# A change to a kernel

A Trainium2 kernel in raw Bass. Each change is traced through the code before it is run; then its result is given, and at the end why.

## The inputs

The reference program's inputs, by name, type and shape:

~~~text
L0_attn_x: float32 [2, 1024, 512]
L0_attn_Wq: float32 [16, 32, 32]
L0_attn_Wdkv: float32 [16, 128, 32]
L0_attn_Wuk: float32 [16, 128, 32]
L0_attn_Wuv: float32 [16, 128, 32]
L0_attn_ln_g: float32 [16, 128]
L0_attn_ln_b: float32 [16, 128]
L0_attn_Wo_h: float32 [16, 32, 32]
L0_attn_Wo: float32 [512, 512]
L0_attn_bo: float32 [512]
L0_ffn_w_gate: float32 [512, 8]
L0_ffn_wi_0: float32 [8, 512, 256]
L0_ffn_wi_1: float32 [8, 512, 256]
L0_ffn_wo: float32 [8, 256, 512]
L0_c: float32 [2, 512]
L0_wmod: float32 [512, 3072]
L1_attn_Wqkv: float32 [512, 1536]
L1_attn_bqkv: float32 [1536]
L1_attn_Wo: float32 [512, 512]
L1_attn_bo: float32 [512]
L1_ffn_W1: float32 [2048, 512]
L1_ffn_W2: float32 [512, 2048]
L1_ffn_W3: float32 [2048, 512]
L1_c: float32 [2, 512]
L1_wmod: float32 [512, 3072]
~~~

## The kernel

This version passes the check below. Parts that the changes do not touch are left out, as marked.

~~~python
from contextlib import ExitStack
import concourse.bass as bass
import numpy as np
from concourse import mybir
P = 128
B, S, D = 2, 1024, 512
TOK = B * S
NT = TOK // P
KC = D // P
H, HD, LAT = 16, 32, 128
HG = P // HD
QB = S // P
QC = 512
NH = S // QC
E, M = 8, 256
F = 2048
FC = F // P
# ... lines 18 to 28 left out
RUN = P // FC
# ... lines 30 to 33 left out
def constant_table():
# ... lines 35 to 39 left out
    while had.shape[0] < P:
        if had.shape[0] == FC:
# ... lines 42 to 58 left out
class Modulation:
    SLOTS = 8
    def __init__(self, t, sem):
# ... lines 62 to 64 left out
        self.rows = [t.at(f"mod_rows{layer}", [P, 6, D], F32, (32, 144)[layer]) for layer in range(2)]
# ... lines 66 to 74 left out
        self.s_ev, self.s_tr, self.s_chain, self.s_out = (
# ... lines 76 to 83 left out
def modulation(nc, t, m, psum, layer, prefetch=None):
    wide, sel = m.wide, m.sel
    cT, sT, t1, t2, masks, ring, s_w, rows, pick = m.cT, m.sT, m.t1, m.t2, m.masks, m.ring, m.s_w, m.rows[layer], m.pick
    s_const, s_c, s_silu, s_pick, s_ps = m.s_const, m.s_c, m.s_silu, m.s_pick, m.s_ps
    s_ev, s_tr, s_out = m.s_ev[layer], m.s_tr[layer], m.s_out[layer]
# ... lines 89 to 91 left out
    with nc.Block() as block:
        if layer == 0:
            @block.sync
            def _(sp):
                sp.dma_start(t.const[:, :], t.d_const[:, 0:C_NEG]).then_inc(s_const, 16)
                sp.dma_start(masks[:, :], t.d_const[:, C_NEG:C_TRI]).then_inc(s_const, 16)
                for l in range(2):
                    for b in range(B):
                        src = t.d_c[l][b, :].rearrange("(k p) -> p k", p=P)
                        sp.dma_start(cT[:, l, :, b], src, allow_slow_non_contiguous=True).then_inc(s_c, 16)
                m.load(nc, sp, t, 0)
                prefetch(sp)
                m.load(nc, sp, t, 1)
            @block.scalar
            def _(act):
                act.wait_ge(s_c, 64)
                nc.scalar.activation(sT[:, :], cT[:, :, :, :].rearrange("p l k b -> p (l k b)"),
                                     ACT.Silu).then_inc(s_silu, 1)
        @block.vector
        def _(dve):
# ... lines 112 to 128 left out
            for s in range(6):
                dve.wait_ge(s_ps, 6 * layer + s + 1)
                nc.vector.tensor_copy(rows[:, s, :], psum[s % 2][:, :]).then_inc(s_ev, 1)
# ... lines 132 to 146 left out
        def _(pe):
            if layer == 0:
                pe.wait_ge(s_pick, 1)
            for s in range(6):
                n = 6 * layer + s
                pe.wait_ge(s_w[n % SLOTS], 16 * (n // SLOTS + 1))
                if s >= 2:
                    pe.wait_ge(s_ev, s - 1)
                for k in range(KC):
                    mm = nc.tensor.matmul(psum[s % 2][HD * k:HD * (k + 1), :], wide[:, layer * KC + k, :],
                                          ring[n % SLOTS][:, k, :], start=True, stop=True)
                mm.then_inc(s_ps, 1)
            for n in range(2 * B):
                s = GATES[n // B]
                pe.wait_ge(s_ev, s + 1)
                nc.tensor.matmul(SPREAD[n][:, :], pick[:, n % B, :], rows[:, s, :],
                                 start=True, stop=True).then_inc(s_tr, 1)
            for i, s in enumerate(COLS):
                for j in range(KC):
                    at = (i * KC + j) * B
                    mm = nc.tensor.matmul(TURNED[:, at:at + B], rows[:, s, j * P:(j + 1) * P], pick[:, :, 0],
                                          start=True, stop=True)
            mm.then_inc(s_tr, 1)
# ... lines 170 to 185 left out
def latent_weights(nc, t, lat, sem, psum):
# ... lines 187 to 198 left out
    with nc.Block() as block:
        @block.tensor
        def _(pe):
            pe.wait_ge(s_w, 16 * 7)
            nc.tensor.matmul(psum[0][:, :], t.avg[:, :], W["dkv"][:, :], start=True, stop=True).then_inc(s_pe, 1)
            pe.wait_ge(s_dve, 1)
            for g in range(KC):
                c = slice(g * P, (g + 1) * P)
                nc.tensor.matmul(psum[1][:, c], wc[:, c], wc[:, c], start=True, stop=True)
                for i, (n, m) in enumerate(pairs):
                    nc.tensor.matmul(psum[2 + i][:, c], W[n][:, c], wg[:, c], start=True, stop=True)
                    nc.tensor.transpose(psum[4 + i][:, c], nat[m][:, c], t.ident)
                    mm = nc.tensor.matmul(psum[6][:, (i * KC + g) * HG:(i * KC + g + 1) * HG], W[n][:, c],
                                          lnb[:, g * HG:(g + 1) * HG], start=True, stop=True)
            mm.then_inc(s_pe, 1)
            pe.wait_ge(s_dve, 2)
            for i, (n, m) in enumerate(pairs):
                for g in range(KC):
                    c = slice(g * P, (g + 1) * P)
                    nc.tensor.matmul(psum[2 + i][:, c], mt[n][:, c], bdt[m][:, c], start=True, stop=True)
                    mm = nc.tensor.matmul(psum[7][:, i * KC + g:i * KC + g + 1], bdt[m][:, c],
                                          col[n][:, g:g + 1], start=True, stop=True)
            mm.then_inc(s_pe, 1)
        @block.vector
        def _(dve):
# ... lines 224 to 241 left out
            for i, (n, m) in enumerate(pairs):
                nc.vector.tensor_tensor(blk4(mt[n][:, :]), blk4(psum[2 + i][:, :]), blk, ALU.mult)
                nc.vector.tensor_copy(bdt[m][:, :], psum[4 + i][:, :])
                part = psum[6][:, i * KC * HG:(i + 1) * KC * HG].rearrange("p (g a) -> p g a", a=HG)
                link(nc.vector.tensor_tensor(own[:, :, :], part,
# ... lines 247 to 249 left out
            nc.vector.memset(own[:, 0, 0:1], 0.0).then_inc(s_dve, 1)
            dve.wait_ge(s_pe, 3)
            scale = float(LAT) ** -0.5
            link(nc.vector.tensor_scalar(t.bd_k[:, :], psum[2][:, :], scale, None, ALU.mult))
            link(nc.vector.tensor_copy(t.bd_v[:, :], psum[3][:, :]))
            link(nc.vector.tensor_scalar(t.kb[:, :], psum[7][:, 0:KC], scale, None, ALU.mult))
            link(nc.vector.tensor_copy(t.vb[:, :], psum[7][:, KC:2 * KC]))
def layer_norm(nc, ctx, t, sem, psum, x, h, layer, half, name, loaded=None, save=None, tmp=128, prefetch=None, stats_done=False, saved=None, prepare=None, mixer=None):
    xn = [t.at(f"{name}_xn{i}", [P, 4, D], F32, tmp + 8 * i) for i in range(2)]
    stats = t.stats
    mv = t.at(f"{name}_mv", [P, NT, 2], F32, tmp + 17)
    std = t.at(f"{name}_std", [P, NT], F32, tmp + 18)
    s_chain, s_var, s_std, s_xn, s_tr, s_ev, s_sv = (
        sem(f"{name}_{n}") for n in ("chain", "var", "std", "xn", "tr", "ev", "sv"))
    GR = NT // 4
    with nc.Block() as block:
        @block.sync
        def _(sp):
            if prefetch is not None:
# ... lines 269 to 279 stand in the diff
            if loaded is not None:
                dve.wait_ge(loaded, 16 * GR)
            if not stats_done:
                for i in range(NT):
                    ins = nc.vector.bn_stats(stats[:, i, :], x[:, i, :])
                link(ins)
            for i in range(NT):
                ins = nc.vector.bn_aggr(mv[:, i, :], stats[:, i, :])
            link(ins)
            nc.vector.tensor_scalar(std[:, :], mv[:, :, 1], EPS, None, ALU.add).then_inc(s_var, 1)
            dve.wait_ge(s_std, 1)
            link(nc.vector.reciprocal(std[:, :], std[:, :]))
            for g in range(GR):
                if g >= 2:
                    dve.wait_ge(s_tr, g - 1)
                for i in range(4):
                    n = 4 * g + i
                    ins = nc.vector.tensor_scalar(xn[g % 2][:, i, :], x[:, n, :], mv[:, n, 0:1], std[:, n:n + 1],
                                                  ALU.subtract, ALU.mult)
                ins.then_inc(s_xn, 1)
            if prepare is not None:
                prepare.low(nc.vector, 0)
# ... lines 302 to 313 stand in the diff
                    for i in range(4):
# ... lines 315 to 324 stand in the diff
            nc.scalar.activation(std[:, :], std[:, :], ACT.Sqrt).then_inc(s_std, 1)
# ... lines 326 to 333 stand in the diff
                for k in range(KC):
                    at = k * B + b
                    dst = h[:, b, k, (g % NH) * QC:(g % NH + 1) * QC] if half == 0 else h[:, g, k, :]
# ... lines 337 to 345 stand in the diff
    turned = [t.at(f"lat_turned{i}", [P, QC], F32, 140 + 2 * i) for i in range(2)]
    tmp = [t.at(f"lat_tmp{i}", [P, QC], F32, 144 + 2 * i) for i in range(2)]
    rt = t.at("lat_rt", [P, B * KC, QB, HG], F32, 148)
    s_y, s_prod, s_vt, s_rt, s_rtd, s_wide, s_turn, s_rb, s_kraw, s_mul, s_add, s_v, s_vev = (
        sem(f"lkv_{n}") for n in ("y", "prod", "vt", "rt", "rtd", "wide", "turn", "rb", "kraw", "mul", "add", "v",
                                  "vev"))
    N = B * KC * NH
    SUB = QC // P
    VT, PY = psum[0], psum[4:8]
    PT, PK, PV = psum[1:3], psum[3:5], psum[5:8]
    def place(n):
        i, c = divmod(n, NH)
        b, g = divmod(i, KC)
        return i, c, b, g
    with nc.Block() as block:
        @block.tensor
        def _(pe):
            def variance(n):
                i, c, _, _ = place(n)
# ... lines 365 to 443 left out
        def _(act):
            act.wait_ge(s_rt, 1)
            nc.scalar.activation(rt[:, :, :, :], rt[:, :, :, :], ACT.Sqrt).then_inc(s_rtd, 1)
            for n in range(N):
                act.wait_ge(s_turn, n + 1)
                if n >= 2:
                    act.wait_ge(s_mul, n - 1)
                nc.scalar.activation(turned[n % 2][:, :], PT[n % 2][:, :], ACT.Copy).then_inc(s_rb, 1)
                i, c, _, g = place(n)
                act.wait_ge(s_mul, n + 1)
                nc.scalar.activation(k_all[:, i, c * QC:(c + 1) * QC], tmp[n % 2][:, :], ACT.Identity,
                                     bias=t.kb[:, g:g + 1]).then_inc(s_add, 1)
class QkvLoads:
# ... lines 457 to 460 left out
    def load(self, sp, t):
        for part in range(3):
            sp.dma_start(self.w[:, part, :, :],
                         t.d_Wqkv.rearrange("(k p) n -> p k n", p=P)[:, :, part * D:(part + 1) * D]
                         ).then_inc(self.s_w, 16)
        sp.dma_start(self.bias[:, :], t.d_bqkv.rearrange("(c p) -> p c", p=P),
                     allow_slow_non_contiguous=True).then_inc(self.s_w, 16)
def project_qkv(nc, t, ld, sem, psum, h, q_all, k_all, v_all, mixer):
    w, bias, s_w = ld.w, ld.bias, ld.s_w
    w_lo = t.at("qkv_wlo", [P, 3, KC, D], FR, 128)
    w_hi = t.at("qkv_whi", [P, 3, KC, D], FR, 152)
    h_lo = t.at("qkv_hlo", [P, B, KC, S], FR, 32)
    under_q = t.at("qkv_hhi", [P, B, KC, S], FR, 0)
    s_whi, s_wlo, s_hhi, s_hlo, s_ps, s_ev, s_vb = (
        sem(f"qkv_{n}") for n in ("whi", "wlo", "hhi", "hlo", "ps", "ev", "vb"))
    GR = B * NH
    OUTS = 2 * KC + QC // P
    parts = [(i % 2, i // 2) for i in range(2 * KC)]
    def here(x, T):
        return x[:, T // NH, :, (T % NH) * QC:(T % NH + 1) * QC]
# ... lines 481 to 488 stand in the diff
                for o in range(OUTS):
                    n = T * OUTS + o
                    if T == 0 and o in (0, 1, 2 * KC):
# ... lines 492 to 497 stand in the diff
                                part, g = parts[o]
                                left, right = a[:, part, k, g * P:(g + 1) * P], z[:, k, :]
                            else:
                                at = (o - 2 * KC) * P
                                left, right = z[:, k, at:at + P], a[:, 2, k, :]
                            mm = nc.tensor.matmul(psum[n % 8][:, :], left, right,
                                                  start=(k == 0 and r == 0), stop=(k == KC - 1 and r == 2))
                    mm.then_inc(s_ps, 1)
        @block.scalar
        def _(act):
            act.wait_ge(s_w, 64)
            for T in range(GR):
                if T == GR - 1:
                    act.wait_ge(s_ps, OUTS)
                elif T:
                    act.wait_ge(s_ps, (T - 1) * OUTS + 1)
                nc.scalar.activation(high(T), here(h, T), ACT.Copy).then_inc(s_hhi, 1)
                if T == 0:
                    for part in range(3):
                        nc.scalar.activation(w_hi[:, part, :, :], w[:, part, :, :], ACT.Copy).then_inc(s_whi, 1)
        @block.vector
        def _(dve):
            def low(T):
                dve.wait_ge(s_hhi, T + 1)
                nc.vector.tensor_tensor(here(h_lo, T), here(h, T), high(T).bitcast(F32),
                                        ALU.subtract).then_inc(s_hlo, 1)
            def low_weights(part):
                dve.wait_ge(s_whi, part + 1)
# ... lines 526 to 533 stand in the diff
                b, c = divmod(T, NH)
                for o in range(OUTS):
                    n = T * OUTS + o
                    dve.wait_ge(s_ps, n + 1)
                    if o < 2 * KC:
                        part, g = parts[o]
                        nc.vector.tensor_scalar((q_all, k_all)[part][:, b * KC + g, c * QC:(c + 1) * QC],
                                                psum[n % 8][:, :], bias[:, part * KC + g:part * KC + g + 1],
                                                scale if part == 0 else 1.0, ALU.add, ALU.mult).then_inc(s_ev, 1)
                    else:
                        if n == 2 * KC:
                            dve.wait_ge(mixer.s_st, 16 * FC)
                        nc.vector.tensor_copy(v_all[:, b * KC:(b + 1) * KC, c * 4 + o - 2 * KC, :],
                                              psum[n % 8][:, :].rearrange("p (g c) -> p g c", g=KC)
                                              ).then_inc(s_ev, 1)
                    if o == 2 and T + 1 < GR:
                        low(T + 1)
HP = 2
STEPS = [(c, tb) for c in range(NH) for tb in range(4 * c + 4)]
# ... lines 553 to 578 left out
def attention(nc, ctx, t, sem, psum, q_all, k_all, v_all, stack_at, name, o_lo, o_hi, ld):
# ... lines 580 to 598 left out
    PIECE = QC // CUT
    ORDER = ring_order(2 * NI - 1)
    PLACE = {what: j for j, what in enumerate(ORDER)}
    def bank(n, what):
# ... lines 603 to 605 left out
    with nc.Block() as block:
        @block.sync
        def _(sp):
            def stack(i, p):
                sp.wait_ge(s_split, i * 6 + 6)
                for r, (x, y) in enumerate(((qh, kh), (qh, kl), (ql, kh))):
                    for part, to in ((x, qs[p]), (y, ks[p])):
                        for a in range(HP):
                            src = part[64 * p + HD * a:64 * p + HD * a + HD, :].bitcast(F32)
# ... lines 615 to 638 left out
        def _(pool):
# ... lines 640 to 645 left out
            def low(i, x, hi, lo, c):
                pool.wait_ge(s_split, i * 6 + 2)
                held()
                part = slice(c * QC, (c + 1) * QC)
                nc.gpsimd.tensor_tensor(lo[:, part], x[:, i, part], hi[:, part].bitcast(F32),
# ... lines 651 to 659 left out
            def low_part(i, c):
                pool.wait_ge(s_ohi, i * NH + c + 1)
                part = slice(c * QC, (c + 1) * QC)
                nc.gpsimd.tensor_tensor(o_lo[:, i, part], q_all[:, i, part], o_hi[:, i, part].bitcast(F32),
# ... lines 664 to 708 left out
        def _(pe):
# ... lines 710 to 717 left out
            def score1(n, u):
# ... lines 719 to 722 left out
                nc.tensor.matmul(bank(n, u)[:, 0:cols], qs[n % 2][0:3 * HD, a, q * P:(q + 1) * P],
                                 ks[n % 2][0:3 * HD, a, c * QC:c * QC + cols], start=True, stop=True).then_inc(s_s1, 1)
            def turn(n, hf):
                pe.wait_ge(s_nm, 2 * n + hf + 1)
                bank_free(n, f"turn{hf}")
                for q in range(4):
                    mm = nc.tensor.transpose(bank(n, f"turn{hf}")[:, q * P:(q + 1) * P],
# ... lines 730 to 755 left out
            def item(i, p, prev, nxt):
                n = 2 * i + p
                for h in range(PAIRS):
# ... lines 759 to 767 left out
                    if nxt is not None and AHEAD[h] and not AHEAD[h - 1]:
# ... lines 769 to 773 left out
                    if nxt is not None and h == TURN_NEXT:
                        turn(n + 1, 0)
                    for s in (2 * h - LAG, 2 * h + 1 - LAG):
                        if s >= 0:
                            pv(i, p, s)
                        elif prev is not None:
# ... lines 780 to 795 left out
        def _(act):
            def rows(i, p, hf):
                act.wait_ge(s_mt, item_base(i, p, 2) + hf + 1)
                for a in range(HP):
                    ins = nc.scalar.activation(qs[p][3 * HD:P, a, hf * QC:(hf + 1) * QC],
                                               bank(2 * i + p, f"turn{hf}")[64 + HD * a:64 + HD * a + HD, :], ACT.Copy)
                ins.then_inc(s_row, 1)
            def store(i, p, c):
                act.wait_ge(s_pv, item_base(i, p, NSTEP) + (4, 12)[c])
                if c == 0 and not (isinstance(i, int) and i == 0):
                    act.wait_ge(s_res[p], i * 64)
                nc.scalar.activation(res[p][:, c * QC:(c + 1) * QC], POD[c][:, :], ACT.Copy).then_inc(s_od, 1)
            def high_part(i, c):
                act.wait_ge(s_div, (i * NH + c + 1) * CUT)
                part = slice(c * QC, (c + 1) * QC)
                nc.scalar.activation(o_hi[:, i, part], q_all[:, i, part], ACT.Copy).then_inc(s_ohi, 1)
            def item(i, p, prev, nxt):
                for s, (c, tb) in enumerate(STEPS):
# ... lines 814 to 818 left out
                    if s >= PTS or prev is not None:
# ... lines 820 to 825 left out
                    if s == 1 and prev is not None:
                        store(*prev, 1)
                    if s == 2 * TURN_OWN + 1:
                        rows(i, p, 1)
                    if s == 3 + LAG:
                        store(i, p, 0)
                    if nxt is not None and s == 2 * TURN_NEXT + 1:
                        rows(*nxt, 0)
            for x, hi in ((q_all, qh), (k_all, kh)):
                nc.scalar.activation(hi[:, :], x[:, 0, :], ACT.Copy).then_inc(s_split, 1)
            rows(0, 0, 0)
# ... lines 837 to 843 left out
            store(NI - 1, 1, 1)
# ... lines 845 to 849 left out
        def _(dve):
            def maxima(i, p, u0, u1):
                units = S1_UNITS[0] + S1_UNITS[1]
                for u in range(u0, u1):
# ... lines 854 to 856 left out
                    here = bank(2 * i + p, u)[:, 0:n]
# ... lines 858 to 882 left out
            def share(i, c):
                for p in range(2):
                    dve.wait_ge(s_res[p], (i + 1) * 64)
                for u in range(CUT):
                    part = slice(c * QC + u * PIECE, c * QC + (u + 1) * PIECE)
                    nc.vector.reciprocal(k_all[:, i, part], k_all[:, i, part]).then_inc(s_inv, 1)
                for u in range(CUT):
                    part = slice(c * QC + u * PIECE, c * QC + (u + 1) * PIECE)
                    dve.wait_ge(s_inv, (i * NH + c) * CUT + u + 1)
                    nc.vector.tensor_tensor(q_all[:, i, part], q_all[:, i, part], k_all[:, i, part],
                                            ALU.mult).then_inc(s_div, 1)
            dve.wait_ge(s_split, 2)
            for x, hi, lo in ((q_all, qh, ql), (k_all, kh, kl)):
                for c in range(2):
                    part = slice(c * QC, (c + 1) * QC)
                    nc.vector.tensor_tensor(lo[:, part], x[:, 0, part], hi[:, part].bitcast(F32),
# ... lines 899 to 903 left out
            def body(i, last):
                for it, nxt in (((i, 0), (i, 1)), ((i, 1), None if last else (i + 1, 0))):
# ... lines 906 to 910 left out
                    if nxt is not None:
# ... lines 912 to 921 left out
            part = slice(QC, 2 * QC)
            nc.vector.tensor_tensor(o_lo[:, NI - 1, part], q_all[:, NI - 1, part], o_hi[:, NI - 1, part].bitcast(F32),
                                    ALU.subtract).then_inc(s_olo, 1)
class ProjectionLoads:
# ... lines 926 to 937 left out
    def high(self, act):
        act.wait_ge(self.s_w, 16)
        act.activation(self.wo_hi[:, :, :], self.wo[:, :, :], ACT.Copy).then_inc(self.s_whi, 1)
# ... lines 941 to 944 left out
def output_projection(nc, ctx, t, sem, psum, o_lo, o_hi, ld, layer, name, prefetch=None, late=None, late_load=None):
# ... lines 946 to 953 left out
    with nc.Block() as block:
        @block.sync
        def _(sp):
            sp.dma_start(bo[:, :], ld.d_bo.rearrange("(o n) -> o n", o=1).broadcast_to([P, D])).then_inc(s_b, 16)
            if prefetch is not None:
                prefetch(sp)
            if late is not None:
                late_load(sp)
                sp.wait_ge(s_ps, NT)
                late.load(sp, late.LATE)
        @block.tensor
        def _(pe):
            for n in range(NT):
                b, q = divmod(n, QB)
                if n >= 4:
                    pe.wait_ge(s_sum, n - 3)
                for k in range(KC):
                    for r, (o, w) in enumerate(((o_hi, wo_hi), (o_hi, wo_lo), (o_lo, wo_hi))):
                        mm = nc.tensor.matmul(psum[n % 4][:, :], o[:, b * KC + k, q * P:(q + 1) * P], w[:, k, :],
                                              start=(k == 0 and r == 0), stop=(k == KC - 1 and r == 2))
                mm.then_inc(s_ps, 1)
                if n == 0:
                    pe.wait_ge(s_vbb, 2)
                    for k in range(KC):
                        for r, (v, w) in enumerate(((vbb_hi, wo_hi), (vbb_hi, wo_lo), (vbb_lo, wo_hi))):
                            mm = nc.tensor.matmul(psum[4][:, :], v[:, k, :], w[:, k, :],
                                                  start=(k == 0 and r == 0), stop=(k == KC - 1 and r == 2))
                    mm.then_inc(s_bp, 1)
        @block.vector
        def _(dve):
            wide = t.vb[:, :].unsqueeze(2).broadcast_to([P, KC, P])
            nc.vector.tensor_copy(vbb_hi[:, :, :], wide).then_inc(s_vbb, 1)
            dve.wait_ge(s_vbb, 1)
            nc.vector.tensor_tensor(vbb_lo[:, :, :], wide, vbb_hi[:, :, :].bitcast(F32), ALU.subtract).then_inc(s_vbb, 1)
            dve.wait_ge(s_bp, 1)
            dve.wait_ge(s_b, 16)
            nc.vector.tensor_tensor(shift[:, :], psum[4][:, :], bo[:, :], ALU.add).then_inc(s_shift, 1)
            dve.wait_ge(s_shift, 1)
            for n in range(NT):
                dve.wait_ge(s_ps, n + 1)
                if n >= TMPS:
                    dve.wait_ge(s_add, n - TMPS + 1)
                nc.vector.tensor_tensor(tmp[n % TMPS][:, :], psum[n % 4][:, :], shift[:, :], ALU.add).then_inc(s_sum, 1)
                dve.wait_ge(s_sum, n + 1)
                nc.vector.tensor_tensor(tmp[n % TMPS][:, :], tmp[n % TMPS][:, :], t.gate[:, layer, 0, n // QB, :],
                                        ALU.mult).then_inc(s_tmp, 1)
                if n >= 3:
                    dve.wait_ge(s_add, n - 2)
                    nc.vector.bn_stats(t.stats[:, n - 3, :], x[:, n - 3, :]).then_inc(s_stats, 1)
            dve.wait_ge(s_add, NT)
            for n in range(NT - 3, NT):
                nc.vector.bn_stats(t.stats[:, n, :], x[:, n, :]).then_inc(s_stats, 1)
        @block.gpsimd
        def _(pool):
            for n in range(NT):
                if n % 4 == 0:
                    pool.wait_ge(s_x[n // 4], 16)
                pool.wait_ge(s_tmp, n + 1)
                nc.gpsimd.tensor_tensor(x[:, n, :], x[:, n, :], tmp[n % TMPS][:, :], ALU.add).then_inc(s_add, 1)
class SparseExperts:
# ... lines 1014 to 1026 left out
        self.s_saved, self.s_early, self.s_whi, self.s_wlo = (
            sem(f"moe_{n}") for n in ("saved", "early", "whi", "wlo"))
        self.s_wi = [sem(f"moe_wi{i}") for i in range(E)]
        self.d_const = t.d_const
    def load(self, sp, experts):
        for e in experts:
            sp.dma_start(self.raw[e][:, :], self.d_wi[e].rearrange("p k w m -> p (k w m)")).then_inc(self.s_wi[e], 16)
    def high(self, act, group):
        for e in self.GROUPS[group]:
            act.wait_ge(self.s_wi[e], 16)
            if e in self.EARLY:
                act.wait_ge(self.s_saved, 16)
            act.activation(self.hi[:, e, :], self.raw[e][:, :], ACT.Copy).then_inc(self.s_whi, 1)
    def low(self, dve, group):
        for e in self.GROUPS[group]:
            dve.wait_ge(self.s_whi, self.ORDER.index(e) + 1)
            dve.tensor_tensor(self.lo[:, e, :], self.raw[e][:, :], self.hi[:, e, :].bitcast(F32),
                              ALU.subtract).then_inc(self.s_wlo, 1)
    def early(self, sp):
# ... lines 1046 to 1072 stand in the diff
                     self.rows[:, u, :]).then_inc(self.s_st, 16)
def sparse_experts(nc, t, sem, psum, moe, h, x, d_res, mixer):
    W, R = moe.WORK, moe.ROUTE
    tri = moe.const[:, 0:P]
    upto = moe.const[:, C_LE - C_TRI:C_LE - C_TRI + E * E].rearrange("p (a b) -> p a b", a=E)
    steps = moe.const[:, C_STEP - C_TRI:C_STEP - C_TRI + P]
    NP = 2 * NT
    tokens = moe.const[:, C_TOK - C_TRI:C_TOK - C_TRI + NP]
    beyond = moe.const[:, C_TOK - C_TRI + NP:C_TOK - C_TRI + NP + TILES]
    CH = 8
    stage = [t.at(f"moe_stage{i}", [P, D], F32, 160 + 2 * i) for i in range(3)]
    logit_rows = t.at("rt_rows", [P, QC], F32, R + 6)
    lg = t.at("rt_logits", [P, NT, E], F32, R)
    cmp_ = t.at("rt_cmp", [P, NT, E], F32, R + 0.5)
    rank = t.at("rt_rank", [P, NT, E], F32, R + 1)
    picks = t.at("rt_picks", [P, 2, NT, E], F32, R + 1.5)
    both = t.at("rt_both", [P, NT, E], F32, R + 2.5)
    place = t.at("rt_place", [P, NT, E], F32, R + 3)
    picked = t.at("rt_picked", [P, 2, NT, E], F32, R + 8)
# ... lines 1092 to 1096 left out
    which = t.at("rt_which", [P, TILES], F32, R + 1)
# ... lines 1098 to 1132 left out
    with nc.Block() as block:
        @block.sync
        def _(sp):
# ... lines 1136 to 1159 left out
            mixer.load(sp)
        @block.tensor
        def _(pe):
# ... lines 1163 to 1234 left out
                mm.then_inc(s_down, 1)
            pe.wait_ge(s_exp, 1)
            pe.wait_ge(moe.s_wlo, E)
            turn(0)
            turn(1)
            for j in range(TILES + 2):
                if j < TILES:
                    up(j)
                if 1 <= j <= TILES:
                    turn_hidden(j - 1)
                if j + 2 < TILES:
                    turn(j + 2)
                if j >= 2:
                    down(j - 2)
            for n in range(NT):
                pe.wait_ge(s_got[n // 4], 32)
                if n >= 4:
                    pe.wait_ge(s_new, n - 3)
# ... lines 1253 to 1258 stand in the diff
            act.wait_ge(s_logit, 1)
            nc.scalar.activation(logit_rows[:, :], psum[0][:, :], ACT.Copy).then_inc(s_lrow, 1)
            moe.high(nc.scalar, 2)
            for n in range(NT):
                act.wait_ge(s_turn, n + 1)
                if n >= 3:
                    act.wait_ge(s_kept[n % 3], 16 * (n // 3))
                nc.scalar.activation(stage[n % 3][:, :], TURN[n % 4][:, :], ACT.Copy).then_inc(s_row, 1)
            act.wait_ge(s_d, 1)
            nc.scalar.activation(ex, m2, ACT.Exp).then_inc(s_e, 1)
            moe.high(nc.scalar, 3)
            def x_high(j):
                act.wait_ge(s_xt, j + 1)
                if j >= 2:
                    act.wait_ge(s_up, j - 1)
                nc.scalar.activation(xt_hi[j % 2][:, :, :].rearrange("p k q -> p (k q)"), XT[j % 2][:, :],
                                     ACT.Copy).then_inc(s_xhi, 1)
            def down_high(j):
                act.wait_ge(s_wo[j % 3], 16 * (j // 3 + 1))
                nc.scalar.activation(wo_hi[j % 3][:, :, :].rearrange("p c d -> p (c d)"), wo_raw[j % 3][:, :],
                                     ACT.Copy).then_inc(s_ohi, 1)
# ... lines 1280 to 1284 left out
            def hidden_high(j):
                act.wait_ge(s_ht, j + 1)
                if j >= 2:
                    act.wait_ge(s_down, j - 1)
                nc.scalar.activation(ht_hi[j % 2][:, :], HT[j % 2][:, 0:M], ACT.Copy).then_inc(s_hhi, 1)
            def evict(j):
                act.wait_ge(s_down, j + 1)
                if j >= 2:
                    act.wait_ge(s_st[j % 2], 16 * (j // 2))
                nc.scalar.activation(out[j % 2][:, :], OUT[j % 2][:, :], ACT.Copy,
                                     scale=wts[:, j:j + 1]).then_inc(s_out, 1)
            x_high(0)
            x_high(1)
            act.wait_ge(s_wts, 1)
            for j in range(TILES + 2):
                if j < TILES:
                    down_high(j)
                    silu(j)
                if 1 <= j <= TILES:
                    hidden_high(j - 1)
                if j + 2 < TILES:
# ... lines 1306 to 1311 stand in the diff
            tt, v = nc.vector.tensor_tensor, nc.vector
            moe.low(nc.vector, 1)
            dve.wait_ge(s_lg, 1)
            link(v.tensor_copy(lg[:, :, :].rearrange("p (T q) e -> p q T e", q=4),
                               psum[1][:, :].rearrange("p (q T c) -> p q T c", q=4, T=4)[:, :, :, 0:E]))
            link(v.memset(rank[:, :, :], 0.0))
            for e in range(E):
                one = lg[:, :, e:e + 1]
                ins = tt(cmp_[:, :, 0:e + 1], one.broadcast_to([P, NT, e + 1]), lg[:, :, 0:e + 1], ALU.is_gt)
                if e + 1 < E:
                    ins = tt(cmp_[:, :, e + 1:E], one.broadcast_to([P, NT, E - e - 1]), lg[:, :, e + 1:E], ALU.is_ge)
                link(ins)
                link(tt(rank[:, :, :], rank[:, :, :], cmp_[:, :, :], ALU.add))
            v.tensor_scalar(both[:, :, :], rank[:, :, :], 2.0, None, ALU.is_lt).then_inc(s_both, 1)
            link(v.tensor_scalar(picks[:, 0, :, :], rank[:, :, :], 0.0, None, ALU.is_equal))
            link(v.tensor_scalar(picks[:, 1, :, :], rank[:, :, :], 1.0, None, ALU.is_equal))
            dve.wait_ge(s_both, 1)
            v.tensor_reduce(count, both[:, :, :].rearrange("p n e -> p e n"), AX.X, ALU.add).then_inc(s_both, 1)
# ... lines 1330 to 1428 left out
        def _(pool):
            pool.wait_ge(s_table, 1)
            for s in range(2):
                part = slice(s * NT, (s + 1) * NT)
                nc.gpsimd.tensor_tensor(filed[:, part, 0, :], table[:, part, :],
                                        tokens[:, part].unsqueeze(2).broadcast_to([P, NT, TILES]), ALU.mult).then_inc(s_filed, 1)
            for i in range(3):
                pool.wait_ge(s_kept[i], 16 * ((NT - i + 2) // 3))
            pool.wait_ge(s_ids, 2)
            AHEAD = 7
            for i in range(TILES + AHEAD):
                j = i - AHEAD
                if i < TILES:
                    if i >= RING:
                        pool.wait_ge(s_xt, i - RING + 1)
                    nc.gpsimd.indirect_dma_start(row[i % RING][:, :], None, moe.d_rows[:, :],
                                                 bass.IndirectOffsetOnAxis(ap=ids[:, i:i + 1], axis=0)
                                                 ).then_inc(s_in[i % RING], 16)
                if j >= 0:
                    pool.wait_ge(s_out, j + 1)
                    nc.gpsimd.indirect_dma_start(moe.d_outs[:, :],
                                                 bass.IndirectOffsetOnAxis(ap=seats[:, j:j + 1], axis=0),
                                                 out[j % 2][:, :], None).then_inc(s_st[j % 2], 16)
# ... lines 1452 to 1460 left out
        for which, src in enumerate(srcs):
# ... lines 1462 to 1464 left out
def feed_forward(nc, ctx, t, sem, psum, h, h_lo, h_hi, x, bufs, sources, layer, name, at0, d_gates=None):
# ... lines 1466 to 1478 left out
    gated = d_gates is not None
    SUB = QC // P
    GR = TOK // QC
    PER = 2 * GR
# ... lines 1483 to 1493 left out
    with nc.Block() as block:
        @block.sync
        def _(sp):
            def gates(i, jj, T):
                if not (isinstance(i, int) and i == 0 and jj == 0):
                    sp.wait_ge(s_prod, chunk(i, GR * jj + T, 0) - 6)
                src = d_gates.rearrange("(t n) e q -> e t n q", n=SUB)[2 * i + jj, T:T + 1, :, :]
                sp.dma_start(gb[T][:, :].rearrange("p (n q) -> p n q", n=SUB),
                             src.broadcast_to([P, SUB, P])).then_inc(s_g[T], 16)
            def body(i, first, last):
                for jj in range(2):
                    if gated:
                        for T in range(GR):
                            gates(i, jj, T)
                    if not (first and jj == 0) and not (last and jj == 1):
                        sp.wait_ge(s_down, chunk(i, GR * jj, 0))
                        bufs.load(nc, 1 - jj, sources(2 * i + jj + 1))
            loop(nc.sync, body)
        @block.tensor
        def _(pe):
            def up(i, g, c):
                jj, T = divmod(g, GR)
# ... lines 1516 to 1522 left out
                for which, bank in ((0, UP0), (1, UP1)):
                    whi, wlo = parts(bufs.hi, which, jj), parts(bufs.lo, which, jj)
                    for k in range(KC):
                        col = slice(c * P, (c + 1) * P)
                        for r, (w, z) in enumerate(((whi, h_hi), (whi, h_lo), (wlo, h_hi))):
                            mm = nc.tensor.matmul(bank[c][:, :], w[:, k, col], z[:, T, k, :],
                                                  start=(k == 0 and r == 0), stop=(k == KC - 1 and r == 2))
                mm.then_inc(s_up, 1)
            def down(i, g, c):
                jj, T = divmod(g, GR)
# ... lines 1533 to 1544 left out
            def body(i, first, last):
                for g in range(PER):
# ... lines 1547 to 1549 left out
                    elif not first:
# ... lines 1551 to 1556 left out
        def _(act):
            def weights(i, jj, which):
                if which == 0:
                    act.wait_ge(bufs.s_w[jj], i * 48 + 48)
                nc.scalar.activation(bufs.hi[jj][:, which, :], bufs.raw[jj][:, which, :],
                                     ACT.Copy).then_inc(s_whi, 1)
# ... lines 1563 to 1567 left out
            def high(i, g, c):
                act.wait_ge(s_prod if gated else s_mul, chunk(i, g, c) + 1)
                nc.scalar.activation(hid_hi[c][:, :], hid[c][:, :], ACT.Copy).then_inc(s_hi, 1)
            def body(i, first, last):
                for g in range(PER):
# ... lines 1573 to 1575 left out
                    jj, T = divmod(g, GR)
# ... lines 1577 to 1580 left out
            for T in range(GR):
                if T == 1:
                    weights(0, 0, 2)
                nc.scalar.activation(h_hi[:, T, :, :], h[:, T, :, :], ACT.Copy).then_inc(s_hh, 1)
            loop(nc.scalar, body)
        @block.vector
        def _(dve):
# ... lines 1588 to 1591 left out
            def product(i, g, c):
# ... lines 1593 to 1598 left out
                if gated:
                    jj, T = divmod(g, GR)
# ... lines 1601 to 1604 left out
            def residual(i, g, final=False):
                T = g % GR
# ... lines 1607 to 1622 left out
            def body(i, first, last):
                for g in range(PER):
                    product(i, g, 0)
                    if g:
                        residual(i, g - 1, last and gated and g > GR)
                    elif not first:
                        residual(i - 1, PER - 1)
                    product(i, g, 1)
                    jj, T = divmod(g, GR)
# ... lines 1632 to 1635 left out
            for T in range(GR):
# ... lines 1637 to 1644 left out
        def _(pool):
            def body(i, first, last):
                for g in range(PER):
                    for c in range(2):
                        pool.wait_ge(s_hi, chunk(i, g, c) + 1)
                        nc.gpsimd.sem_inc(s_seen, 1)
                        nc.gpsimd.tensor_tensor(hid_lo[c][:, :], hid[c][:, :],
                                                hid_hi[c][:, :].bitcast(F32), ALU.subtract).then_inc(s_lo, 1)
            loop(nc.gpsimd, body)
def ffn_weights(nc, ctx, t, sem, psum, wd, nat, s_nat, store):
    s_had, s_hev, s_dev, s_st = (sem(f"fw_{n}") for n in ("had", "hev", "dev", "stored"))
    NBL = F // (2 * P)
    with nc.Block() as block:
        @block.sync
        def _(sp):
            for j in range(NBL):
                sp.wait_ge(s_hev, j + 1)
                sp.wait_ge(s_dev, j + 1)
                sp.dma_start(store[j, :, :, :], wd[:, 2 * j:2 * j + 2, :]).then_inc(s_st, 16)
        @block.tensor
        def _(pe):
            for c in range(FC):
                pe.wait_ge(s_nat, 16 * 4)
                if c >= 8:
                    pe.wait_ge(s_dev if c % 2 else s_hev, c // 2 - 3)
                nc.tensor.matmul(psum[c % 8][:, :], t.had, nat[:, c, :], start=True, stop=True).then_inc(s_had, 1)
        @block.scalar
        def _(act):
            for c in range(0, FC, 2):
                act.wait_ge(s_had, c + 1)
                nc.scalar.activation(wd[:, c, :], psum[c % 8][:, :], ACT.Copy).then_inc(s_hev, 1)
        @block.vector
        def _(dve):
            for c in range(1, FC, 2):
                dve.wait_ge(s_had, c + 1)
                nc.vector.tensor_copy(wd[:, c, :], psum[c % 8][:, :]).then_inc(s_dev, 1)
# ... lines 1681 to 1683 left out
def build(nc, d, d_const, d_out):
    ctx = ExitStack()
    with ctx:
# ... lines 1687 to 1696 left out
        t.s_mix = [ctx.enter_context(nc.semaphore(f"mix_{n}")) for n in ("across", "done", "ev", "st", "in0", "in1", "in2", "in3")]
        t.s_proj = [[ctx.enter_context(nc.semaphore(f"proj{layer}_{n}"))
                     for n in ("w", "b", "whi", "wlo", *(f"x{g}" for g in range(NT // 4)))] for layer in range(2)]
        psum = [ctx.enter_context(nc.psum_tensor(f"bank{i}", [P, QC], F32)) for i in range(8)]
# ... lines 1701 to 1715 left out
        def at(name, shape, dt, kib):
            return nc.alloc_sbuf_tensor_at(name, shape, dt, offset=base + int(kib * 1024))
        t.at = at
# ... lines 1719 to 1728 left out
        d_turned = nc.dram_tensor("ffn_turned", [P, FC, D], F32, kind="Internal").ap()
# ... lines 1730 to 1736 left out
                def _(sp):
                    sp.dma_start(d_y, x[:, :, :]).then_inc(s, 16)
                    sp.wait_ge(s, 16)
# ... lines 1740 to 1742 left out
            def _(dve):
                nc.vector.memset(t.eps[:, :], EPS).then_inc(s_eps, 1)
                dve.wait_ge(s_eps, 1)
# ... lines 1746 to 1750 left out
                def _(sp):
                    sp.sem_clear(range(numbers[0], numbers[-1] + 1))
# ... lines 1753 to 1763 left out
        modulation(nc, t, mod, psum, 0, prefetch=first_loads)
# ... lines 1765 to 1781 left out
        mixer = RowMixer(t, d["L1_ffn_W2"], d_turned)
        sparse_experts(nc, t, sem, psum, moe, h, x, d_res, mixer)
# ... lines 1784 to 1786 left out
        layer_norm(nc, ctx, t, sem, psum, x, h, 1, 0, "ln1a", save=d_res, tmp=64, stats_done=True, mixer=mixer,
# ... lines 1788 to 1790 left out
        project_qkv(nc, t, qkv, sem, psum, h, q_all, k_all, v_all, mixer)
# ... lines 1792 to 1795 left out
        nat, s_nat = region("ffn_nat", 64, [P, FC, D]), sem("ffn_nat_loaded")
# ... lines 1797 to 1800 left out
        wd = region("ffn_wd", 96, [P, FC, D])
# ... lines 1802 to 1820 left out
def laid_out(name, a):
# ... lines 1822 to 1831 left out
    if name == "L1_ffn_W2":
        return a.reshape(D, FC, P // RUN, RUN).transpose(1, 3, 2, 0).reshape(P, FC, D)
# ... lines 1834 to 1853 left out
~~~

## The check

Each version is built for the chip and then run in the instruction-level simulator with its race detector on. The run must end, and the outputs must be finite and agree with the reference within bounds. A version can fail by a data race, a semaphore race, a deadlock, NaN or inf, wrong values, a read of memory that it has not written, or a refusal by the build. The simulator fills memory that was never written with NaN and refuses most reads of bytes that still belong to an earlier tile. The race detector takes semaphore waits and drains, with what follows from them, as order. Queue order serves between TensorE's matmuls and transposes, except in the row-tile case below; on another engine it does not order a compute instruction's write after an earlier compute instruction's read, whatever the distance. It also counts as data races, when nothing orders them, two engines on one PSUM bank and 32-partition quadrant, reads included; two matmuls from different row tiles of one tiling mode into one bank and quadrant; and two Pool instructions in which different Q7 cores both read or both write the same 16 partitions, the cores being counted from each operand's start partition. A wait on an engine's compute instruction covers its earlier compute instructions. Most reads of SBUF or PSUM bytes last written under another tensor's name are refused, padding included.

## Change 1, to the kernel above

~~~diff
--- before.py
+++ after.py
@@ -269,11 +269,11 @@
                 prefetch()
             if save is not None:
                 sp.dma_start(save, x[:, :, :]).then_inc(s_sv if saved is None else saved, 16)
-                if mixer is not None:
-                    for u in range(FC):
-                        mixer.store(sp, u)
                 if saved is None:
                     sp.wait_ge(s_sv, 16)
+                if mixer is not None:
+                    for u in range(mixer.SECOND):
+                        mixer.store(sp, u)
         @block.vector
         def _(dve):
             link = chained(dve, s_chain)
@@ -302,12 +302,12 @@
         @block.tensor
         def _(pe):
             if mixer is not None:
-                for u in range(mixer.BEFORE):
-                    mixer.mix(nc.tensor, psum[4:8], u)
+                for u in range(mixer.FIRST, mixer.SECOND):
+                    mixer.mix(nc.tensor, psum[4 + u % 4], u)
             for g in range(GR):
                 pe.wait_ge(s_xn, g + 1)
                 if g == 1 and mixer is not None:
-                    pe.wait_ge(mixer.s_ev, mixer.BEFORE)
+                    pe.wait_ge(mixer.s_ev, mixer.SECOND)
                 if g >= 2:
                     pe.wait_ge(s_ev, 4 * (g - 1))
                 for k in range(KC):
@@ -315,10 +315,6 @@
                         mm = nc.tensor.transpose(psum[4 * (g % 2) + k][:, i * P:(i + 1) * P],
                                                  xn[g % 2][:, i, k * P:(k + 1) * P], t.ident)
                 mm.then_inc(s_tr, 1)
-            if mixer is not None:
-                pe.wait_ge(s_ev, KC * (GR - 1))
-                for u in range(mixer.BEFORE, FC):
-                    mixer.mix(nc.tensor, psum[0:4], u)
         @block.scalar
         def _(act):
             act.wait_ge(s_var, 1)
@@ -326,8 +322,8 @@
             if prepare is not None:
                 prepare.high(nc.scalar, 0)
             if mixer is not None:
-                for u in range(mixer.BEFORE):
-                    mixer.keep(nc.scalar, psum[4:8], u)
+                for u in range(mixer.FIRST, mixer.SECOND):
+                    mixer.keep(nc.scalar, psum[4 + u % 4], u)
             for g in range(GR):
                 act.wait_ge(s_tr, g + 1)
                 b = g // NH
@@ -337,9 +333,6 @@
                     nc.scalar.activation(dst, psum[4 * (g % 2) + k][:, :],
                                          ACT.Identity, scale=t.mod[:, layer, 2 * half + 1, at:at + 1],
                                          bias=t.mod[:, layer, 2 * half, at:at + 1]).then_inc(s_ev, 1)
-            if mixer is not None:
-                for u in range(mixer.BEFORE, FC):
-                    mixer.keep(nc.scalar, psum[0:4], u)
 def latent_keys_values(nc, ctx, t, sem, psum, h, k_all, v_all):
     prod = [t.at(f"lat_prod{i}", [P, QC], F32, 128 + 2 * i) for i in range(4)]
     wide = [t.at(f"lat_wide{i}", [P, QC // P, HG, HD], F32, 136 + 2 * i) for i in range(2)]
@@ -481,8 +474,14 @@
     def high(T):
         return here(under_q, T + 1) if T + 1 < GR else here(h_lo, 0)
     with nc.Block() as block:
+        @block.sync
+        def _(sp):
+            for u in range(mixer.SECOND, FC):
+                mixer.store(sp, u)
         @block.tensor
         def _(pe):
+            for u in range(mixer.SECOND, FC):
+                mixer.mix(nc.tensor, psum[u - mixer.SECOND + 1], u)
             for T in range(GR):
                 pe.wait_ge(s_hlo, T + 1)
                 hi, lo = high(T), here(h_lo, T)
@@ -492,6 +491,8 @@
                         pe.wait_ge(s_wlo, (1, 2, 3)[(0, 1, 2 * KC).index(o)])
                     if n >= 8:
                         pe.wait_ge(s_ev, n - 7)
+                    elif n:
+                        pe.wait_ge(mixer.s_ev, mixer.SECOND + n)
                     for k in range(KC):
                         for r, (a, z) in enumerate(((w_hi, hi), (w_hi, lo), (w_lo, hi))):
                             if o < 2 * KC:
@@ -526,8 +527,13 @@
                 nc.vector.tensor_tensor(w_lo[:, part, :, :], w[:, part, :, :], w_hi[:, part, :, :].bitcast(F32),
                                         ALU.subtract).then_inc(s_wlo, 1)
             scale = float(HD) ** -0.5
+            for u in range(mixer.SECOND, mixer.SECOND + 4):
+                mixer.keep_late(nc.vector, psum[u - mixer.SECOND + 1], u)
             low(0)
-            for part in range(3):
+            low_weights(0)
+            for u in range(mixer.SECOND + 4, FC):
+                mixer.keep_late(nc.vector, psum[u - mixer.SECOND + 1], u)
+            for part in range(1, 3):
                 low_weights(part)
             nc.vector.tensor_copy(t.vb[:, :], bias[:, 2 * KC:3 * KC]).then_inc(s_vb, 1)
             for T in range(GR):
@@ -1046,27 +1052,30 @@
         sp.dma_start(self.wg[:, :, :], self.d_wgate).then_inc(self.s_early, 16)
         sp.dma_start(self.const[:, :], self.d_const[:, C_TRI:C_END]).then_inc(self.s_early, 16)
 class RowMixer:
-    BEFORE = 9
+    FIRST, SECOND = 5, 9
     def __init__(self, t, d_w2, d_turned):
         self.rows = t.at("mix_rows", [P, FC, D], F32, 96)
-        self.across = t.at("mix_across", [P, P], F32, 156)
+        self.across = t.at("mix_across", [P, P], F32, 177)
         self.d_w2, self.d_turned, self.d_const = d_w2, d_turned, t.d_const
         self.s_across, self.s_done, self.s_ev, self.s_st, *self.s_in = t.s_mix
     def load(self, sp):
         sp.dma_start(self.across[:, :], self.d_const[:, C_ACROSS:C_ALL]).then_inc(self.s_across, 16)
         for g in range(4):
             sp.dma_start(self.rows[:, 4 * g:4 * g + 4, :], self.d_w2[:, 4 * g:4 * g + 4, :]).then_inc(self.s_in[g], 16)
-    def mix(self, pe, banks, u):
+    def mix(self, pe, bank, u):
         if u == 0:
             pe.wait_ge(self.s_across, 16)
         if u % 4 == 0:
             pe.wait_ge(self.s_in[u // 4], 16)
-        if u >= 4:
+        if 4 <= u < self.SECOND:
             pe.wait_ge(self.s_ev, u - 3)
-        pe.matmul(banks[u % 4][:, :], self.across[:, :], self.rows[:, u, :], start=True, stop=True).then_inc(self.s_done, 1)
-    def keep(self, act, banks, u):
+        pe.matmul(bank[:, :], self.across[:, :], self.rows[:, u, :], start=True, stop=True).then_inc(self.s_done, 1)
+    def keep(self, act, bank, u):
         act.wait_ge(self.s_done, u + 1)
-        act.activation(self.rows[:, u, :], banks[u % 4][:, :], ACT.Copy).then_inc(self.s_ev, 1)
+        act.activation(self.rows[:, u, :], bank[:, :], ACT.Copy).then_inc(self.s_ev, 1)
+    def keep_late(self, dve, bank, u):
+        dve.wait_ge(self.s_done, u + 1)
+        dve.tensor_copy(self.rows[:, u, :], bank[:, :]).then_inc(self.s_ev, 1)
     def store(self, sp, u):
         sp.wait_ge(self.s_ev, u + 1)
         sp.dma_start(self.d_turned[RUN * u:RUN * (u + 1), :, :].rearrange("r c d -> c r d"),
@@ -1253,6 +1262,8 @@
                 for s in range(2):
                     mm = nc.tensor.matmul(SUM[n % 4][:, :], t.ident, got[s][:, n, :], start=(s == 0), stop=(s == 1))
                 mm.then_inc(s_sum, 1)
+            for u in range(mixer.FIRST):
+                mixer.mix(nc.tensor, psum[4 + u % 4], u)
         @block.scalar
         def _(act):
             moe.high(nc.scalar, 1)
@@ -1306,6 +1317,8 @@
                     x_high(j + 2)
                 if j >= 2:
                     evict(j - 2)
+            for u in range(mixer.FIRST):
+                mixer.keep(nc.scalar, psum[4 + u % 4], u)
         @block.vector
         def _(dve):
             link = chained(dve, s_chain)
~~~

### Trace

1. The hunks in order.
 - layer_norm sync: the `s_sv` wait now precedes the stores, and the stores cover u = 0..8 only.
 - layer_norm tensor: mixes 5..8 replace 0..8; the bank argument is `psum[4 + u % 4]`; the g == 1 wait stays at 9.
 - layer_norm tensor tail: mixes 9..15 into banks 0..3 go, with the wait `s_ev >= KC*(GR-1)`.
 - layer_norm scalar: keeps 5..8 remain, the tail keeps go.
 - project_qkv: a sync block with stores 9..15; PE mixes 9..15 into banks 1..7; a PE wait on `mixer.s_ev` for 1 <= n < 8; DVE `keep_late` for 9..15.
 - RowMixer: FIRST = 5, SECOND = 9; `across` moves from 156 to 177 KiB; `mix` waits on `s_ev` only for 4 <= u < 9; `keep_late` is new.
 - sparse_experts: PE mixes 0..4 and scalar keeps 0..4 at their tails.

2. Save and stores. `if saved is None: sp.wait_ge(s_sv, 16)` still follows the save DMA on the same sequencer. Could the move lose the protection of x? It only moves earlier, and no block ends before it. Stores 0..8 wait for `s_ev >= u + 1`, 1..9. Keeps 0..4 come from sparse_experts and 5..8 from this block, so 9 is reached.

3. Coverage of u. Mixes are 0..4, 5..8 and 9..15, and keeps and stores cover 0..15. The stores put 9*16 + 7*16 = 256 on `s_st`, and the DVE waits for 16*FC = 256 at n == 8. Only the full total is waited on, so transfers in flight across the two blocks cannot satisfy it early.

4. Bank reuse for u < 9. Banks are 4,5,6,7,4 and then 5,6,7,4. At u = 4 PE waits `s_ev >= 1`, so keep 0 has left bank 4. At u = 5 it waits 2, and bank 5 was u = 1. At u = 8 it waits 5, and bank 4 was u = 4. Every reuse waits for exactly the eviction four back.

5. The g == 1 transposes write banks 4..7. PE waits `mixer.s_ev >= 9` first; keeps 5..8 run on ScalarE before its g loop and depend only on `s_done`. Could ScalarE be stuck first? It waits on `s_var` from DVE, and PE's mixes need nothing from that block. No cycle forms. Group 0 uses banks 0..3.

6. The removed tail's wait protected banks 0..3 from ScalarE reads before mixes 9..15. Those mixes now sit after the layer_norm Block and write banks 1..7 at once. The kernel's Blocks hand over banks this way throughout (project_qkv itself starts at bank 0 with no wait on the norm's evictions), so the handover rests on the end of the Block. The same handover orders ScalarE's keeps before DVE's increments on `s_ev`, leaving one incrementing engine at a time.

7. project_qkv banks. u = 9 uses bank 1, u = 12 bank 4, u = 15 bank 7: seven distinct banks, so the missing reuse wait in `mix` is harmless. Product n = 1 writes bank 1 and waits `s_ev >= 10`, which is keep 9. n = 4 waits 13, which is keep 12 for bank 4. n = 7 waits 16, which is keep 15. n = 0 uses bank 0, where no mix went. n = 8 takes the `s_ev >= 1` arm for bank 0, and n = 9 waits for the eviction of bank 1. OUTS = 2*4 + 4 = 12, so all n < 8 lie in T = 0.

8. Is there a cycle in project_qkv? PE issues all seven mixes, waiting only for `s_in[3]` at u = 12. DVE keeps 9..12, then low(0) waits `s_hhi >= 1`, which ScalarE gives after `s_w`. low_weights(0) waits `s_whi >= 1`, likewise. Keeps 13..15 need `s_done` 14..16, already produced. PE's o = 1 needs `s_wlo >= 2`, which comes after keep 15 on DVE and needs nothing from PE's products. ScalarE at T = 1 waits `s_ps >= 1`: product 0 needs `s_hlo` 1 and `s_wlo` 1, both available. The stores need `s_ev` 10..16. The DVE wait for 256 comes at n == 8, after all keeps, so it ends.

9. Data of `rows`. It spans 96..128 KiB. w_lo is 128..152, w_hi 152..176, h_lo 32..64, under_q 0..32: none touches it. keep_late writes `rows[:, u, :]` after `s_done`, so PE has read it and the loading DMA has landed. v_all writes wait for all the stores. The copy is fp32 PSUM to SBUF on VectorE, a legal form by the Trainium skill's PSUM page; the full-height matmul is one row tile with a 512-column output, one bank.

10. `across`. [P, P] F32 is 512 bytes a partition, 177..177.5 KiB. At 156 it would now be overwritten by ScalarE's w_hi, so the move is needed. w_hi ends at 128 + 24 + 24 = 176, a full KiB below. Does the qkv bias or a routing tile lie at 177? The bias is 12 floats, 48 bytes; its address and ROUTE's value stand in left-out lines, as does the base of the space. The printed lines show no overlap and no total can be formed.

11. The tail of sparse_experts. PE mixes 0..3 write banks 4..7 with no wait on readers of the block. The last sums, n = 12..15, go to `SUM[n % 4]`, and DVE may still be reading them, since PE has waited only `s_new >= 12`. Is SUM one of banks 4..7? Its definition is left out. If it is banks 0..3, the sums are elsewhere.

12. Other readers of 4..7 in that block: TURN, HT and OUT. Before the sums PE waits `s_got[n // 4] >= 32`. By the order of the data those gathers need the scatters, which wait `s_out >= j + 1` from ScalarE's evict, which itself follows its other reads. DVE's reads of HT feed the matmuls of `down`. Those accesses are therefore ordered before the mixes, so far as the chain is printed.

13. Deadlock in that tail: `mixer.load(sp)` is the last sync item, and PE needs `s_across` 16 and `s_in[0]`, `s_in[1]`. Nothing printed on SP before it depends on the mixes. ScalarE's keeps follow `evict(TILES - 1)` and wait only on `s_done`; no later ScalarE work is in the block. Mix 4 waits `s_ev >= 1`, from keep 0. It closes.

14. Weighing. Counts, banks and waits agree in all three blocks. What remains open is the SUM banks and the occupant of 177 KiB, neither shown to clash. The riskiest new access is the products of n = 1..7 against late keeps, closed by `pe.wait_ge(mixer.s_ev, mixer.SECOND + n)`. The forecast is a pass, with a data race in the experts' tail or at 177 KiB as the likeliest failure.

Verdict before the run: it passes the check (chance of passing: 70 in 100).

### Result

The version passed the check. It also gave the right result on a Trainium2 chip.

## Why change 1 passed

A near version failed with a data race:

~~~text
RaceCondition: Single-core race (core 0)
WRITE(qkv_whi_13126) without proper synchronization with prior op READ(mix_across_7535) which is PE instruction #3145, but this WRITE is only synchronized with PE instructions through #3143.
Prior Instruction I-13149 :  PE Matmult out=[dt.float32@bank2_set:[[512, 128], [1, 512]]] in=[dt.float32@mix_rows_7534_set+5120:[[8192, 128], [1, 512]], dt.float32@mix_across_7535_set:[[128, 128], [1, 128]]] start_tensor_calc=True stop_tensor_calc=True tile_size=(128, 128) tile_position=(0, 0)  update:S[mix_done]++1
[cut]
~~~

From that version to this one:

~~~diff
--- before.py
+++ after.py
@@ -1056,5 +1056,5 @@
     def __init__(self, t, d_w2, d_turned):
         self.rows = t.at("mix_rows", [P, FC, D], F32, 96)
-        self.across = t.at("mix_across", [P, P], F32, 156)
+        self.across = t.at("mix_across", [P, P], F32, 177)
         self.d_w2, self.d_turned, self.d_const = d_w2, d_turned, t.d_const
         self.s_across, self.s_done, self.s_ev, self.s_st, *self.s_in = t.s_mix
~~~

The change moves mixes 9..15 out of `layer_norm`. They now stand at the head of `project_qkv`'s PE queue, as `mixer.mix(nc.tensor, psum[u - mixer.SECOND + 1], u)`. Each reads `self.across`. In the same Block ScalarE writes `w_hi` after only `act.wait_ge(s_w, 64)` and its own `high(0)`; no wait there covers a mix.

`w_hi` is placed at 152 and takes 3*4*512*4 bytes, 24 KiB, so it fills 152..176 KiB. Part 0 alone covers 152..160. At the old 156, `across` (512 bytes) lay inside it. At 177 it lies above the end.

The near version's message shows this overlap: a WRITE of `qkv_whi` against a READ of `mix_across` by a matmul into bank2 with `mix_rows` offset 5120. That offset is 10*512, so u = 10, and 10 - 9 + 1 gives bank 2. The writer was ordered only through PE #3143, and the read is #3145. The only line that differs is the address of `across`.

The kernel before the change kept `across` at 156 safely, because every mix ran in `layer_norm`'s Block, before `project_qkv`'s Block began. The rule about unordered accesses comes from the check and the message; the addresses come from the code.

The trace in hindsight. Step 10 decided it: it placed `w_hi` at 152..176 KiB and `across` at 177..177.5, and said that at 156 ScalarE's `w_hi` would overwrite it, which the near run confirms as a race. Step 14 named another access as the riskiest, but step 10 had already covered this one.

Steps 10 to 13 rested partly on left-out lines: the place of the qkv bias, `ROUTE`, the banks of `SUM`, and the earlier sync lines. Step 6 rested on how a Block ends. The pass settles these for the simulator: no clash at 177 KiB, no bank conflict from mixes 0..4 and no deadlock was found. The correct chip result is separate evidence for that run. It does not show where `SUM` lies.

To carry over. When reads of a buffer move into a later Block, compare the buffer's address range with everything that Block writes before any wait on those reads; here a constant operand at 156 KiB lay inside `w_hi`'s 152..176.
